# A change to a kernel

A Trainium2 kernel in raw Bass. Each change is traced through the code before it is run; then its result is given, and at the end why.

## The inputs

From the reference program:

~~~python
kernel_name = 'mk_prb_d1_jaxref_r8_3e673c'
~~~

The reference program's inputs, by name, type and shape:

~~~text
L0_attn_x: float32 [8, 512, 128]
L0_attn_ln_g: float32 [128]
L0_attn_ln_b: float32 [128]
L0_attn_combine_w: float32 [128, 256]
L0_attn_combine_b: float32 [128]
L0_attn_f_in_w: float32 [512, 128]
L0_attn_f_conv_w: float32 [256, 4]
L0_attn_f_conv_b: float32 [256]
L0_attn_f_x_w: float32 [40, 256]
L0_attn_f_dt_w: float32 [256, 8]
L0_attn_f_dt_b: float32 [256]
L0_attn_f_A_log: float32 [256, 16]
L0_attn_f_D: float32 [256]
L0_attn_f_out_w: float32 [128, 256]
L0_attn_b_in_w: float32 [512, 128]
L0_attn_b_conv_w: float32 [256, 4]
L0_attn_b_conv_b: float32 [256]
L0_attn_b_x_w: float32 [40, 256]
L0_attn_b_dt_w: float32 [256, 8]
L0_attn_b_dt_b: float32 [256]
L0_attn_b_A_log: float32 [256, 16]
L0_attn_b_D: float32 [256]
L0_attn_b_out_w: float32 [128, 256]
L0_ffn_router_w: float32 [8, 128]
L0_ffn_gate_w: float32 [8, 352, 128]
L0_ffn_up_w: float32 [8, 352, 128]
L0_ffn_down_w: float32 [8, 128, 352]
~~~

## The kernel

This version passes the check below. Parts that the changes do not touch are left out, as marked.

~~~python
import concourse.bass as bass
from concourse import mybir
from contextlib import ExitStack
F32 = mybir.dt.float32
I32 = mybir.dt.int32
U32 = mybir.dt.uint32
ALU = mybir.AluOpType
ACT = mybir.ActivationFunctionType
AX_X = mybir.AxisListType.X
P = 128
NB, L, H = 8, 512, 128
KB = L // P
NBLK = NB * KB
DI, DS, DR, NTAP = 256, 16, 8, 4
NDBC = DR + 2 * DS
G, DD = 4, 32
R = DS // G
J = DI // DD
RH = 2
NSTEP = J * R // RH
UNITS = 2 * NB
E, IF, IFP = 8, 352, 384
NCH = IFP // P
NTILE = NBLK + E - 1
EPS = 1e-5
LAST = UNITS * NSTEP
NP = 3
NA, NH = 3, 10
LEAD = 4
LATE = 2
NW, ND = 2, 2
SILU_SET, EXP_SET = "silu_and_others", "natural_log_exp_and_others"
C_ON_DVE = (LAST - 5, LAST - 3, LAST - 1)
C_ID, C_TRI, C_SEL, C_IOTA, C_THR, C_NOTFIRST, C_TILE = 0, 128, 256, 288, 296, 328, 584
C_SPREAD = C_TILE + NTILE
C_END = C_SPREAD + 4 * P
NCOL = 14
def front_step(v, k):
    return NSTEP * v + k
def fronts(m, k):
    return [v for v in range(1, UNITS) if front_step(v, k) == m]
def turns(m, k):
    return [b for b in range(1, NB) if NSTEP * 2 * b + k == m]
def ln_step(c, part):
    return part - 1 if c == 0 else 2 * (c - 1) + (0, 2, 3, 4, 5)[part]
def norms(m, part):
    return [c for c in range(NB) if ln_step(c, part) == m]
R0 = ln_step(NB - 1, 4) + 1
F0 = R0 + 20
G0 = F0 + 15 * NTILE // 4 + 17
def tiles_at(m, k, more=0):
    return [n for n in range(NTILE + more) if F0 + 15 * n // 4 + k == m]
def gather_step(b):
    return G0 + 5 * b if b >= NB - LATE else max(G0 + 5 * b, NSTEP * (2 * b + 2) + 14)
def gathers(m, k):
    return [b for b in range(NB) if gather_step(b) + k == m]
def out_step(b, k):
    s0 = NSTEP * (2 * b + 1)
    if b < NB - 1:
        return s0 + NSTEP + (12, 12, 13, 13, 12, 14, 15)[k]
    return s0 + (16, 16, 17, NSTEP + 6, 16, NSTEP + 6, NSTEP + 6)[k]
STEPS = max(LAST + 6, out_step(NB - 1, 6) + 1, gather_step(NB - 1) + 9)
def place(s):
    return s // 4, s % 2, (s // 2) % 2
def c_on_pool(m):
    return m + 1 - sum(x <= m for x in C_ON_DVE)
def c_on_dve(m):
    return sum(x <= m for x in C_ON_DVE)
def mamba_moe_kernel(nc, x, in_wT, conv_wT, x_wT, dt_wT, A_log, out_w, comb_wT, comb_b,
                     col_vectors, router_wT, gate_up, down, consts, out):
    ctx = ExitStack()
    with ctx:
        def sb(name, shape, dt=F32):
            return ctx.enter_context(nc.sbuf_tensor(name, shape, dt))
        def sem(name):
            return ctx.enter_context(nc.semaphore(name))
        def sems(name, n):
            return [sem(f"{name}{i}") for i in range(n)]
        def dram(name, shape, dt=F32):
            return nc.dram_tensor(name, shape, dt, kind="Internal").ap()
# ... lines 81 to 86 left out
        def by_batch(t, b):
            return t.rearrange("(b k p) h -> b p k h", b=NB, p=P)[b]
        cst = sb("cst", [P, C_END])
        ones = sb("ones", [P, P])
        neg_half = sb("neg_half", [P, 1])
        w_in = sb("w_in", [P, 2, NTAP + 1, DI])
        w_x = sb("w_x", [P, 2, 2, NDBC])
        w_dt = sb("w_dt", [DR, 2, DI])
        diag_D = sb("diag_D", [P, P])
        w_out = sb("w_out", [P, 2, 2, H])
# ... lines 97 to 104 left out
        rstd = sb("rstd", [P, NB, 2, KB])
        shift = sb("shift", [P, NB, 2, KB])
        xnT = sb("xnT", [P, L])
        xpad = sb("xpad", [P, L + 6])
        xi = sb("xi", [P, 2, 2, L])
        tmpA = sb("tmpA", [P, 2, L])
        tmpB = sb("tmpB", [P, 2, L])
        du = sb("du", [P, 3, L])
        zs = sb("zs", [P, 2, 2, L])
# ... lines 114 to 135 left out
        def bank(name):
            return ctx.enter_context(nc.psum_tensor(name, [P, 512], F32))
        Y, F, M = bank("y"), bank("front"), bank("moe")
        in_b = ctx.enter_context(nc.psum_tensor("in_b", [P, R + 1, L], F32))
# ... lines 140 to 142 left out
        def spread(j):
            return cst[:, C_SPREAD + j % 4 * P:C_SPREAD + (j % 4 + 1) * P]
# ... lines 145 to 150 left out
        def conv_bias(d, h):
            return cols[:, 2 * d + h:2 * d + h + 1]
        def dt_bias(d, h):
            return cols[:, 4 + 2 * d + h:5 + 2 * d + h]
        def scratch(i, n=NBLK * E):
            return gu_w[:, i // 3, :, :].rearrange("p a b -> p (a b)")[:, (i % 3) * 256:(i % 3) * 256 + n]
# ... lines 157 to 172 left out
        pe_wout, pe_xn_turned, pe_logits, pe_x_turned = sem("pe_wout"), sem("pe_xn_turned"), sem("pe_logits"), sem("pe_x_turned")
        pe_in, pe_z, pe_dbc, pe_dt = sem("pe_in"), sem("pe_z"), sem("pe_dbc"), sem("pe_dt")
        pe_first, pe_du, pe_y, pe_out = sem("pe_first"), sem("pe_du"), sem("pe_y"), sem("pe_out")
        pe_route, pe_xs, pe_gate, pe_up, pe_down = sem("pe_route"), sem("pe_xs"), sem("pe_gate"), sem("pe_up"), sem("pe_down")
        act_xnT, act_logits, act_xpad = sem("act_xnT"), sem("act_logits"), sem("act_xpad")
        act_xn, act_xn2 = sem("act_xn"), sem("act_xn2")
        act_xin, act_xi, act_z, act_zs = sem("act_xin"), sem("act_xi"), sem("act_z"), sem("act_zs")
        act_dbc, act_dt = sem("act_dbc"), sem("act_dt")
        act_exp, act_log, act_A, act_decay = sem("act_exp"), sem("act_log"), sem("act_A"), sem("act_decay")
        act_first, act_thf, act_xsT, act_ys = sem("act_first"), sem("act_thf"), sem("act_xsT"), sem("act_ys")
        act_y, act_D, act_up, act_out = sem("act_y"), sem("act_D"), sem("act_up"), sem("act_out")
        dve_const, dve_win, dve_diag, dve_wout = sem("dve_const"), sem("dve_win"), sem("dve_diag"), sem("dve_wout")
        dve_norm, dve_shift = sem("dve_norm"), sem("dve_shift")
        dve_delta, dve_du = sem("dve_delta"), sem("dve_du")
        dve_mult, dve_scan, dve_C, dve_gated = sem("dve_mult"), sem("dve_scan"), sem("dve_C"), sem("dve_gated")
        dve_sum, dve_route = sem("dve_sum"), sem("dve_route")
        dve_late = sem("dve_late")
        pool_zero, pool_rstd, pool_base, pool_fin = sem("pool_zero"), sem("pool_rstd"), sem("pool_base"), sem("pool_fin")
        pool_delta, pool_du, pool_C = sem("pool_delta"), sem("pool_du"), sem("pool_C")
        pool_gated, pool_acted, pool_sum = sem("pool_gated"), sem("pool_acted"), sem("pool_sum")
        pool_late = sem("pool_late")
        N_PREFIX = 6
        N_POS, N_TILE_EXPERT = 19, 22
        def wait_delta(e, v, h):
            if v == 0:
                e.wait_ge(dve_delta, h + 1)
            else:
                e.wait_ge(pool_delta, 2 * (v - 1) + h + 1)
        def wait_du(e, v, h):
            if v == 0:
                e.wait_ge(dve_du, h + 1)
            else:
                e.wait_ge(pool_du, 2 * (v - 1) + h + 1)
        def wait_gated(e, i):
            if i < 2 * UNITS - 1:
                e.wait_ge(pool_gated, i + 1)
            else:
                e.wait_ge(dve_gated, 1)
        def wait_sum(e, b):
            if b < NB - 1:
                e.wait_ge(pool_sum, b + 1)
            else:
                e.wait_ge(dve_sum, 1)
        def du_slot(v, h):
            return 1 + v % 2 if h else 0
        def wait_c(e, m):
            e.wait_ge(pool_C, c_on_pool(m))
            if c_on_dve(m):
                e.wait_ge(dve_C, c_on_dve(m))
        def wait_pair(e, q):
            if q == 0:
                e.wait_ge(act_first, 2)
            else:
                e.wait_ge(in_pair[q % NP], 32 * ((q - 1) // NP + 1 if q % NP else q // NP))
        def sync_program(e):
# ... lines 228 to 239 left out
            def store_norm(c):
                e.wait_ge(act_xn, c + 1)
                e.dma_start(by_batch(xn_d, c), xn[:, :, :]).then_inc(out_xn, 16)
            def store_base(c):
                e.wait_ge(pool_base, c + 1)
                e.dma_start(by_batch(base_d, c), xin[:, c % 2, :, :]).then_inc(out_base[c % 2], 16)
            def load_again(b):
                e.wait_ge(pe_x_turned, b)
                e.dma_start(xn2[:, :, :], by_batch(x, b)).then_inc(in_again, 16)
            def store_dbc(v):
                e.wait_ge(act_dbc, v + 1)
                if v >= 2:
                    e.wait_ge(in_bc[v % 2], 32 * (v // 2))
                e.dma_start(dbc_d[v % 2], dbc[:, :]).then_inc(out_dbc, 16)
            def load_bc(v):
                k = v % 2
                e.wait_ge(out_dbc, 16 * (v + 1))
                if v == 1:
                    e.wait_ge(dve_win, 4)
                if v >= 2:
                    e.wait_ge(dve_mult, NSTEP * (v - 1))
                    wait_c(e, NSTEP * (v - 1) - 1)
                for dst, row in ((B_rep, DR), (C_rep, DR + DS)):
                    e.dma_start(dst[:, k, :, :].rearrange("p r t -> p (r t)"),
                                dbc_d[k, row:row + DS, :].rearrange("(g r) t -> g (r t)", g=G)
                                .unsqueeze(0).broadcast_to([DD, G, R * L])).then_inc(in_bc[k], 16)
            def load_pair(v, p):
                q = 4 * v + p
                wait_delta(e, v, p // 2)
                if q >= NP:
                    e.wait_ge(act_decay, 4 * (q - NP) + 4)
                for j in range(2):
                    c = (2 * p + j) % 4 * DD
                    e.dma_start(delta_rep[:, q % NP, j, :], tmpA[c:c + DD, p // 2, :]
                                .unsqueeze(1).broadcast_to([DD, G, L])).then_inc(in_pair[q % NP], 16)
# ... lines 275 to 279 left out
            def clear_sorted(n):
                w = min(KB, NTILE - n)
                if n == 0:
                    e.wait_ge(pool_zero, 1)
                e.dma_start(flat[:, n:n + w, :],
                            up_f[:, :, :].rearrange("p a c -> p (a c)")[:, 0:w * H].rearrange(
                                "p (n h) -> p n h", h=H)).then_inc(out_clear, 16)
            for m in range(STEPS):
# ... lines 288 to 298 left out
                    store_dbc(v)
                for v in fronts(m, -9):
                    load_bc(v)
                for v in fronts(m, -6):
                    load_pair(v, 0)
                for v in fronts(m, -5):
                    load_pair(v, 1)
                for v in fronts(m, -2):
                    load_pair(v, 2)
                if s == 2 and u < UNITS:
                    load_pair(u, 3)
                for c in norms(m, 1):
                    store_norm(c)
                for c in norms(m, 2):
                    store_base(c)
                if s == NSTEP - 2 and u % 2 == 1:
                    b = u // 2
# ... lines 316 to 322 left out
                        dst = out if b >= NB - LATE else attn_d
                        e.dma_start(by_batch(dst, b), base_in[:, :, :]).then_inc(out_attn, 16)
                for c in range(NB):
                    if R0 + 2 + 2 * c == m:
                        e.wait_ge(out_xn, 16 * (c + 1))
                        if c >= 2:
                            e.wait_ge(out_sort[c % 2], 64 * (c // 2))
# ... lines 330 to 367 left out
            for k in range(2):
                e.wait_ge(out_fin[k], 16 * (NB - LATE) // 2)
        def tensor_program(e):
            def turn_xn(c):
                e.wait_ge(act_xn, c + 1)
                if c == 0:
                    e.wait_ge(act_first, 2)
                else:
                    e.wait_ge(act_logits, c)
                for k in range(KB):
                    i = e.transpose(M[:, k * P:(k + 1) * P], xn[:, k, :], ident)
                i.then_inc(pe_xn_turned, 1)
            def router(c):
                e.wait_ge(act_xnT, c + 1)
                for k in range(KB):
                    i = e.matmul(M[:, k * E:(k + 1) * E], xnT[:, k * P:(k + 1) * P], rw[:, :], start=True, stop=True)
                i.then_inc(pe_logits, 1)
            def turn_x(b):
                e.wait_ge(act_xn2, b + 1)
                if b == 0:
                    e.wait_ge(in_front, 64)
                else:
                    e.wait_ge(act_z, 2 * (2 * b - 1) + 2)
                    if b >= 2:
                        e.wait_ge(act_out, b - 1)
                for k in range(KB):
                    i = e.transpose(F[:, k * P:(k + 1) * P], xn2[:, k, :], ident)
                i.then_inc(pe_x_turned, 1)
            def in_proj(v, h, part):
                b, d = divmod(v, 2)
                if part:
                    pass
                elif h and v:
                    e.wait_ge(act_xin, 2 * v - 1)
                elif d == 0 and h == 0:
                    e.wait_ge(act_xpad, b + 1)
                    if v == 0:
                        e.wait_ge(dve_win, 2)
                elif v:
                    if v == 1:
                        e.wait_ge(dve_win, 4)
                    e.wait_ge(act_z, 2 * (v - 1) + 2)
                for k in range(2 * part, 2 * part + 2):
                    at = k if d == 0 else 2 * (NTAP - 1) - k
                    i = e.matmul((M if v == 0 and h else F)[:, :], w_in[:, d, k, h * P:(h + 1) * P], xpad[:, at:at + L],
                                 start=(k == 0), stop=(k == NTAP - 1))
                if part:
                    i.then_inc(pe_in, 1)
            def z_proj(v, h):
                b, d = divmod(v, 2)
                if h:
                    e.wait_ge(act_z, 2 * v + 1)
                elif v:
                    e.wait_ge(act_dt, 2 * v + 2)
                else:
                    e.wait_ge(act_first, 2)
                e.matmul(F[:, :], w_in[:, d, NTAP, h * P:(h + 1) * P], xpad[:, 3:3 + L],
                         start=True, stop=True).then_inc(pe_z, 1)
            def x_proj(v):
                d = v % 2
                e.wait_ge(act_xi, 2 * v + 2)
                if v == 0:
                    e.wait_ge(in_rest, 112)
                for h in range(2):
                    i = e.matmul(F[0:NDBC, :], w_x[:, d, h, :], xi[:, v % 2, h, :], start=(h == 0), stop=(h == 1))
                i.then_inc(pe_dbc, 1)
            def dt_proj(v, h):
                d = v % 2
                if h and v:
                    e.wait_ge(act_dt, 2 * v + 1)
                else:
                    e.wait_ge(act_dbc, v + 1)
                e.matmul((M if v == 0 and h else F)[:, :], w_dt[:, d, h * P:(h + 1) * P], dbc[0:DR, :], start=True, stop=True).then_inc(pe_dt, 1)
            def spread_du(v, j):
                wait_du(e, v, j // 4)
                if J * v + j >= 2:
                    e.wait_ge(dve_scan, 2 * (J * v + j - 1))
                e.matmul(in_b[:, R * (j % 2), :], spread(j), du[:, du_slot(v, j // 4), :],
                         start=True, stop=True).then_inc(pe_du, 1)
            def first_pair():
                e.wait_ge(in_back, 48)
                wait_delta(e, 0, 0)
                e.wait_ge(act_dt, 2)
                for j in range(2):
                    e.matmul((F, M)[j][:, :], spread(j), tmpA[:, 0, :], start=True, stop=True).then_inc(pe_first, 1)
            def first_skip():
                e.wait_ge(dve_diag, 1)
                e.wait_ge(dve_wout, 1)
                e.matmul(Y[:, :], diag_D[:, :], xi[:, 0, 0, :], start=True, stop=False, skip_group_check=True)
            def sum_states(u, p, rh):
                m = NSTEP * u + 4 * p
                if m and p % 2 == 0 and rh == 0:
                    e.wait_ge(act_D, 2 * u + p // 2)
                wait_c(e, m + 2 + rh)
                for r in range(RH):
                    for w in range(2):
                        c = (2 * p + w) % 4
                        i = e.matmul(Y[c * DD:(c + 1) * DD, :], sel, hs[:, (m + 2 * w + rh) % NH, r * L:(r + 1) * L],
                                     start=False, stop=(rh == 1 and r == RH - 1), skip_group_check=True)
                if rh:
                    i.then_inc(pe_y, 1)
            def bias_mm(b):
                if b < NB - 1:
                    e.wait_ge(act_z, 2 * (2 * b + 3) + 2)
                else:
                    e.wait_ge(act_out, NB - 1)
                if b == 0:
                    e.wait_ge(dve_const, 1)
                e.matmul(F[:, :].rearrange("p (k h) -> p k h", k=KB), ones[0:1, :],
                         comb_bias[:, :].unsqueeze(1).broadcast_to([1, KB, H]),
                         start=True, stop=False, skip_group_check=True)
            def out_mm(b, q):
                wait_gated(e, 4 * b + q)
                for k in range(KB):
                    i = e.matmul(F[:, k * H:(k + 1) * H], yg[:, q // 2, q % 2, k * P:(k + 1) * P],
                                 w_out[:, q // 2, q % 2, :], start=False, stop=(q == 3), skip_group_check=True)
                i.then_inc(pe_out, 1)
# ... lines 485 to 490 left out
            for d in range(2):
                for h in range(2):
                    i = e.matmul(Y[:, (2 * d + h) * H:(2 * d + h + 1) * H], outw_t[:, d, h * P:(h + 1) * P],
                                 combw_t[:, d, :], start=True, stop=True)
            i.then_inc(pe_wout, 1)
            x_proj(0)
            dt_proj(0, 0)
            dt_proj(0, 1)
            first_pair()
            spread_du(0, 0)
            first_skip()
            for m in range(STEPS):
                u, s = divmod(m, NSTEP)
                if m % 2 and m + 1 < LAST:
# ... lines 505 to 528 left out
                if m >= 8 and m - 8 < LAST and (m - 8) % 4 == 0:
                    u2, s2 = divmod(m - 8, NSTEP)
                    sum_states(u2, s2 // 4, 1)
                for c in norms(m, 2):
                    turn_xn(c)
                for c in norms(m, 3):
                    router(c)
                for b in turns(m, -17):
                    turn_x(b)
                if m < 2:
                    z_proj(0, m)
                for v in fronts(m, -15):
                    in_proj(v, 0, 0)
                for v in fronts(m, -14):
                    in_proj(v, 0, 1)
                for v in fronts(m, -13):
                    in_proj(v, 1, 0)
                for v in fronts(m, -12):
                    in_proj(v, 1, 1)
                for v in fronts(m, -11):
                    x_proj(v)
# ... lines 550 to 586 left out
        def scalar_program(e):
# ... lines 588 to 591 left out
            e.dma_start(combw_t, comb_wT).then_inc(in_rest, 16)
            e.dma_start(rw[:, :], router_wT).then_inc(in_rest, 16)
            e.dma_start(comb_bias[:, :], comb_b).then_inc(in_rest, 16)
            def normalize(dst, src, c, i, done):
                for k in range(KB):
                    o = e.activation(dst[:, k, :], src[:, k, :], ACT.Identity, scale=rstd[:, c, i, k:k + 1],
                                     bias=shift[:, c, i, k:k + 1])
                o.then_inc(done, 1)
            def norm_one(c):
                e.wait_ge(dve_shift, min(c, 1) + 1)
                e.wait_ge(in_x[c % 2], 16 * (c // 2 + 1))
                if c:
                    e.wait_ge(out_xn, 16 * c)
                    e.wait_ge(pe_xn_turned, c)
                    e.wait_ge(pool_base, c)
                normalize(xn, xin[:, c % 2, :, :], c, 0, act_xn)
            def norm_two(b):
                e.wait_ge(dve_shift, min(b, 1) + 1)
                if b == 0:
                    e.wait_ge(in_x[0], 16)
                else:
                    e.wait_ge(in_again, 16 * b)
                normalize(xn2, xn2 if b else xin[:, 0, :, :], b, 1, act_xn2)
            def turned_xn(c):
                e.wait_ge(pe_xn_turned, c + 1)
                e.copy(xnT[:, :], M[:, :]).then_inc(act_xnT, 1)
            def keep_logits(c):
                e.wait_ge(pe_logits, c + 1)
                e.copy(logits[:, c * KB:(c + 1) * KB, :].rearrange("p k e -> p (k e)"),
                       M[:, 0:KB * E]).then_inc(act_logits, 1)
            def turned_x(b):
                e.wait_ge(pe_x_turned, b + 1)
                if b == 0:
                    e.wait_ge(dve_const, 4)
                    e.wait_ge(in_front, 64)
                if b:
                    e.wait_ge(pe_z, 2 * (2 * b - 1) + 2)
                e.activation(xpad[:, 3:3 + L], F[:, :], ACT.Identity,
                             scale=cols[:, 12:13], bias=cols[:, 13:14]).then_inc(act_xpad, 1)
            def first_xi(h):
                e.wait_ge(pe_in, h + 1)
                e.activation(xi[:, 0, h, :], (F, M)[h][:, :], ACT.Silu, bias=conv_bias(0, h)).then_inc(act_xi, 1)
            def keep_xi(v, h):
                e.wait_ge(pe_in, 2 * v + h + 1)
                if v >= 2:
                    e.wait_ge(act_D, 2 * (v - 2) + 1)
                    wait_du(e, v - 2, 1)
                e.activation(xi[:, v % 2, h, :], F[:, :], ACT.Identity, bias=conv_bias(v % 2, h)).then_inc(act_xin, 1)
            def keep_z(v, h):
                e.wait_ge(pe_z, 2 * v + h + 1)
                if v >= 2:
                    wait_gated(e, 2 * (v - 2) + h)
                e.copy(zs[:, v % 2, h, :], F[:, :]).then_inc(act_z, 1)
            def silu(v):
                if v < UNITS:
                    e.wait_ge(act_xin, 2 * v)
                    t = xi[:, v % 2, :, :]
                    e.activation(t, t, ACT.Silu).then_inc(act_xi, 2)
                e.wait_ge(act_z, 2 * (v - 1) + 2)
                t = zs[:, (v - 1) % 2, :, :]
                e.activation(t, t, ACT.Silu).then_inc(act_zs, 2)
            def dbc_out(v):
                e.wait_ge(pe_dbc, v + 1)
                if v >= 1:
                    e.wait_ge(out_dbc, 16 * v)
                    e.wait_ge(pe_dt, 2 * v)
                e.copy(dbc[:, :], F[0:NDBC, :]).then_inc(act_dbc, 1)
            def dt_out(v, h):
                e.wait_ge(pe_dt, 2 * v + h + 1)
                if v >= 1:
                    wait_pair(e, 4 * (v - 1) + 2 * h)
                    wait_pair(e, 4 * (v - 1) + 2 * h + 1)
                t = M if v == 0 and h else F
                e.activation(tmpA[:, h, :], t[:, :], ACT.Relu, bias=dt_bias(v % 2, h))
                e.activation(tmpB[:, h, :], t[:, :], ACT.Abs, bias=dt_bias(v % 2, h)).then_inc(act_dt, 1)
            def softplus(v):
                e.wait_ge(act_dt, 2 * v + 2)
                e.activation(tmpB[:, :, :], tmpB[:, :, :], ACT.Exp, scale=-1.0).then_inc(act_exp, 1)
                e.wait_ge(act_exp, v + 1)
                for h in range(2):
                    e.activation(tmpB[:, h, :], tmpB[:, h, :], ACT.Ln, bias=1.0).then_inc(act_log, 1)
            def next_y(i):
                u, h = divmod(i, 2)
                e.wait_ge(pe_y, 2 * i + 2)
                if u >= 2:
                    e.wait_ge(pe_out, i - 3)
                e.copy(yg[:, u % 2, h, :], Y[:, :]).then_inc(act_y, 1)
                u, h = divmod(i + 1, 2)
                e.wait_ge(act_y, i + 1)
                e.wait_ge(act_xi, i + 2)
                e.activation(Y[:, :], xi[:, u % 2, h, :], ACT.Copy,
                             scale=cols[:, 8 + 2 * (u % 2) + h:9 + 2 * (u % 2) + h]).then_inc(act_D, 1)
            def decay(m):
                u, s = divmod(m, NSTEP)
                p, rh, jj = place(s)
                q, d = 4 * u + p, u % 2
                if s % 4 == 0:
                    wait_pair(e, q)
                if m == 0:
                    e.wait_ge(act_A, 2)
                    e.wait_ge(dve_const, 5)
                if m >= 2 * NA and m % 2 == 0:
                    e.wait_ge(dve_scan, m - 2 * NA + 2)
                src = delta_rep[:, q % NP, jj, 1:L] if d == 0 else delta_rep[:, q % NP, jj, 0:L - 1]
                for r in range(RH * rh, RH * rh + RH):
                    i = e.activation(dA[:, m // 2 % NA, r * L + 1:(r + 1) * L], src, ACT.Exp,
                                     scale=A_sb[:, d, 2 * p + jj, r:r + 1])
                i.then_inc(act_decay, 1)
            e.preload_act_table_set(SILU_SET)
            norm_two(0)
            turned_x(0)
            first_xi(0)
# ... lines 704 to 708 left out
            e.mul(A_sb[:, :, :, :], A_sb[:, :, :, :], -1.0).then_inc(act_A, 1)
            dbc_out(0)
            dt_out(0, 0)
            dt_out(0, 1)
            softplus(0)
            for j in range(2):
                e.wait_ge(pe_first, j + 1)
                e.copy(delta_rep[:, 0, j, :], (F, M)[j][:, :]).then_inc(act_first, 1)
            for m in range(LEAD):
                decay(m)
            for m in range(STEPS):
                if m < 2:
                    keep_z(0, m)
                for b in turns(m, -16):
                    turned_x(b)
                for v in fronts(m, -13):
                    keep_xi(v, 0)
                for v in range(1, UNITS + 1):
                    if front_step(v, -11) == m:
                        e.preload_act_table_set(SILU_SET)
                        if v < UNITS:
                            keep_xi(v, 1)
# ... lines 731 to 734 left out
                    dbc_out(v)
                for v in fronts(m, -9):
                    dt_out(v, 0)
                for v in fronts(m, -8):
                    dt_out(v, 1)
                    softplus(v)
                for v in fronts(m, -6):
                    keep_z(v, 0)
                for v in fronts(m, -5):
                    keep_z(v, 1)
                for c in norms(m, 3):
                    turned_xn(c)
                for c in norms(m, 4):
                    keep_logits(c)
                if m % 8 == 5 and 0 <= m // 8 - 1 < 2 * UNITS - 1:
                    next_y(m // 8 - 1)
# ... lines 751 to 771 left out
                if m == F0 + 6:
                    e.wait_ge(pe_xs, 1)
                    e.copy(xsT[:, 0, :], M[:, IFP:IFP + P]).then_inc(act_xsT, 1)
                for n in tiles_at(m, 9):
                    if (m + 11) % NSTEP:
                        e.preload_act_table_set(SILU_SET)
                    e.wait_ge(pe_gate, n + 1)
                    e.wait_ge(pe_xs, min(n + 2, NTILE))
                    if n >= 3:
                        e.wait_ge(pe_down, n - 2)
# ... lines 782 to 788 left out
                    decay(m + LEAD)
                for c in norms(m, 1):
                    norm_one(c)
                for b in turns(m, -18):
                    norm_two(b)
        def vector_program(e):
            def moments_of(first, n, rows, done):
                mom = moments[:, first:first + n, :, :]
                for k in range(n * KB):
                    o = e.bn_stats(stats[:, k, :], rows[:, k, :])
                o.then_inc(dve_norm, 1)
                e.wait_ge(dve_norm, done + 1)
                for k in range(n * KB):
                    o = e.bn_aggr(moments[:, first + k // KB, k % KB, :], stats[:, k, :])
                o.then_inc(dve_norm, 1)
                e.wait_ge(dve_norm, done + 2)
                e.tensor_scalar(rstd[:, first:first + n, 0, :], mom[:, :, :, 1], EPS, None, ALU.add).then_inc(dve_norm, 1)
                e.wait_ge(dve_norm, done + 3)
                e.scalar_tensor_tensor(rstd[:, first:first + n, 1, :], rstd[:, first:first + n, 0, :], EPS,
                                       mom[:, :, :, 1], ALU.mult, ALU.add).then_inc(dve_norm, 1)
            def shifts(first, n):
                e.wait_ge(pool_rstd, min(first, 1) + 1)
                for i in range(2):
                    o = e.scalar_tensor_tensor(shift[:, first:first + n, i, :], rstd[:, first:first + n, i, :], -1.0,
                                               moments[:, first:first + n, :, 0], ALU.mult, ALU.mult)
                o.then_inc(dve_shift, 1)
# ... lines 815 to 845 left out
            def times_C(m):
                u, s = divmod(m, NSTEP)
                p, rh, jj = place(s)
                e.wait_ge(dve_scan, m + 1)
                e.tensor_tensor(hs[:, m % NH, :], hs[:, m % NH, :],
                                C_rep[:, u % 2, RH * rh:RH * rh + RH, :].rearrange("p r t -> p (r t)"),
                                ALU.mult).then_inc(dve_C, 1)
            def last_gate():
                u, h = UNITS - 1, 1
                e.wait_ge(pe_y, 4 * UNITS)
                e.wait_ge(pe_out, 4 * (u // 2))
                e.tensor_tensor(yg[:, u % 2, h, :], Y[:, :], zs[:, u % 2, h, :], ALU.mult).then_inc(dve_gated, 1)
            def last_out():
                e.wait_ge(pe_out, 4 * NB)
                e.wait_ge(dve_late, 1)
                e.tensor_tensor(base_in[:, :, :].rearrange("p k h -> p (k h)"), F[:, :],
                                base_in[:, :, :].rearrange("p k h -> p (k h)"), ALU.add).then_inc(dve_sum, 1)
            def route():
# ... lines 864 to 919 left out
                e.wait_ge(dve_route, 21)
                e.tensor_scalar(ej_i[:, :], tmp[:, 0:NTILE], float(E - 1), None, ALU.min).then_inc(dve_route, 1)
            e.memset(ones[:, :], 1.0).then_inc(dve_const, 1)
            e.memset(neg_half[:, :], -0.5).then_inc(dve_const, 1)
            e.memset(xpad[:, 0:NTAP - 1], 0.0).then_inc(dve_const, 1)
            e.memset(xpad[:, L + NTAP - 1:], 0.0).then_inc(dve_const, 1)
            e.memset(dA[:, :, 0:R * L + 1:L], 0.0).then_inc(dve_const, 1)
            e.wait_ge(in_x[0], 16)
            moments_of(0, 1, xin[:, 0, :, :], 0)
            shifts(0, 1)
            def fold_conv(d):
                e.tensor_tensor(w_in[:, d, 0:NTAP, :],
                                inw_t[:, d, 0:DI].unsqueeze(1).broadcast_to([P, NTAP, DI]),
                                cwb[:, d, :, :], ALU.mult).then_inc(dve_win, 1)
                e.tensor_copy(w_in[:, d, NTAP, :], inw_t[:, d, DI:2 * DI]).then_inc(dve_win, 1)
# ... lines 935 to 938 left out
            fold_conv(1)
            e.wait_ge(in_all_x, 16)
            moments_of(1, NB - 1, x_rest, 4)
            e.wait_ge(pe_wout, 1)
            e.tensor_copy(w_out[:, :, :, :].rearrange("p d h o -> p (d h o)"), Y[:, :]).then_inc(dve_wout, 1)
            shifts(1, NB - 1)
            for h in range(2):
                e.wait_ge(act_log, h + 1)
                e.tensor_tensor(tmpA[:, h, :], tmpA[:, h, :], tmpB[:, h, :], ALU.add).then_inc(dve_delta, 1)
                e.wait_ge(dve_delta, h + 1)
                e.wait_ge(act_xi, h + 1)
                e.tensor_tensor(du[:, du_slot(0, h), :], tmpA[:, h, :], xi[:, 0, h, :], ALU.mult).then_inc(dve_du, 1)
            for m in range(STEPS):
                u, s = divmod(m, NSTEP)
                if m == LAST + 1:
                    b = NB - 1
                    e.wait_ge(in_gather[b % 2], 64 * (b // 2 + 1))
                    e.wait_ge(in_base, 16 * (b + 1))
# ... lines 957 to 972 left out
                    if m % 2 and x in (m - 1, m):
                        times_C(x)
        def gpsimd_program(e):
            def inverse_root(first, n):
                e.wait_ge(dve_norm, 4 * min(first, 1) + 4)
                if first == 0:
                    e.wait_ge(dve_const, 2)
                r = rstd[:, first:first + n, :, :].rearrange("p c i k -> p (c i k)")
                e.tensor_tensor(r, r, neg_half[:, :].broadcast_to([P, n * 2 * KB]), ALU.pow).then_inc(pool_rstd, 1)
            def add_base(c):
                e.wait_ge(act_xn, c + 1)
                if c == 0:
                    e.wait_ge(act_xn2, 1)
                e.tensor_tensor(xin[:, c % 2, :, :], xin[:, c % 2, :, :], xn[:, :, :], ALU.add).then_inc(pool_base, 1)
            inverse_root(0, 1)
            e.memset(up_f[:, :, :], 0.0).then_inc(pool_zero, 1)
            inverse_root(1, NB - 1)
            for m in range(STEPS):
                u, s = divmod(m, NSTEP)
                for c in norms(m, 1):
                    add_base(c)
                for h in range(2):
                    for v in fronts(m, -7 + h):
                        e.wait_ge(act_log, 2 * v + h + 1)
                        e.tensor_tensor(tmpA[:, h, :], tmpA[:, h, :], tmpB[:, h, :], ALU.add).then_inc(pool_delta, 1)
                        e.wait_ge(pool_delta, 2 * (v - 1) + h + 1)
                        e.wait_ge(act_xi, 2 * v + h + 1)
# ... lines 1000 to 1024 left out
                        e.tensor_tensor(t, t, xnT[:, :], ALU.add).then_inc(pool_sum, 1)
                for c in range(NB):
                    for k in range(KB):
                        if R0 + 3 + 2 * c + k // 2 == m:
                            if k == 0:
                                e.wait_ge(in_sort[c % 2], 16 * (c // 2 + 1))
                            if c == 0 and k == 0:
# ... lines 1032 to 1072 left out
def shape_constants():
# ... lines 1074 to 1080 left out
    c[:, C_NOTFIRST:C_NOTFIRST + E * NBLK] = np.tile(np.arange(NBLK) > 0, E)
# ... lines 1082 to 1084 left out
def kernel(**inputs):
# ... lines 1086 to 1089 left out
    def both(name, lay):
        return np.ascontiguousarray(np.stack([lay(a[f"L0_attn_{d}_{name}"]) for d in "fb"]))
    def halves(v):
        return v.reshape(2, P).T
# ... lines 1094 to 1119 left out
    for name, v in arrays.items():
        v = np.ascontiguousarray(v)
        fed["in_" + name] = v
        args.append(nc.dram_tensor("in_" + name, v.shape, mybir.dt.from_np(v.dtype), kind="ExternalInput").ap())
    out = nc.dram_tensor("out_0", (NBLK * P, H), F32, kind="ExternalOutput").ap()
# ... lines 1125 to 1128 left out
~~~

## The check

Each version is built for the chip and then run in the instruction-level simulator with its race detector on. The run must end, and the outputs must be finite and agree with the reference within bounds. A version can fail by a data race, a semaphore race, a deadlock, NaN or inf, wrong values, a read of memory that it has not written, or a refusal by the build. The simulator fills memory that was never written with NaN and refuses most reads of bytes that still belong to an earlier tile.

## Change 1, to the kernel above

~~~diff
--- before.py
+++ after.py
@@ -42,22 +42,22 @@
 def turns(m, k):
     return [b for b in range(1, NB) if NSTEP * 2 * b + k == m]
 def ln_step(c, part):
-    return part - 1 if c == 0 else 2 * (c - 1) + (0, 2, 3, 4, 5)[part]
+    return 3 * c + (-3, 0, 1, 2, 3, 4, 5)[part]
 def norms(m, part):
     return [c for c in range(NB) if ln_step(c, part) == m]
-R0 = ln_step(NB - 1, 4) + 1
-F0 = R0 + 20
+R0 = ln_step(NB - 1, 6) + 1
+F0 = R0 + 17
 G0 = F0 + 15 * NTILE // 4 + 17
 def tiles_at(m, k, more=0):
     return [n for n in range(NTILE + more) if F0 + 15 * n // 4 + k == m]
 def gather_step(b):
-    return G0 + 5 * b if b >= NB - LATE else max(G0 + 5 * b, NSTEP * (2 * b + 2) + 14)
+    return G0 + 5 * b - 1 if b >= NB - LATE else max(G0 + 5 * b, NSTEP * (2 * b + 2) + 14)
 def gathers(m, k):
     return [b for b in range(NB) if gather_step(b) + k == m]
 def out_step(b, k):
     s0 = NSTEP * (2 * b + 1)
     if b < NB - 1:
-        return s0 + NSTEP + (12, 12, 13, 13, 12, 14, 15)[k]
+        return s0 + NSTEP + (11, 11, 12, 12, 11, 13, 14)[k]
     return s0 + (16, 16, 17, NSTEP + 6, 16, NSTEP + 6, NSTEP + 6)[k]
 STEPS = max(LAST + 6, out_step(NB - 1, 6) + 1, gather_step(NB - 1) + 9)
 def place(s):
@@ -88,7 +88,6 @@
             return t.rearrange("(b k p) h -> b p k h", b=NB, p=P)[b]
         cst = sb("cst", [P, C_END])
         ones = sb("ones", [P, P])
-        neg_half = sb("neg_half", [P, 1])
         w_in = sb("w_in", [P, 2, NTAP + 1, DI])
         w_x = sb("w_x", [P, 2, 2, NDBC])
         w_dt = sb("w_dt", [DR, 2, DI])
@@ -175,7 +174,7 @@
         pe_first, pe_du, pe_y, pe_out = sem("pe_first"), sem("pe_du"), sem("pe_y"), sem("pe_out")
         pe_route, pe_xs, pe_gate, pe_up, pe_down = sem("pe_route"), sem("pe_xs"), sem("pe_gate"), sem("pe_up"), sem("pe_down")
         act_xnT, act_logits, act_xpad = sem("act_xnT"), sem("act_logits"), sem("act_xpad")
-        act_xn, act_xn2 = sem("act_xn"), sem("act_xn2")
+        act_rstd, act_xn, act_xn2 = sem("act_rstd"), sem("act_xn"), sem("act_xn2")
         act_xin, act_xi, act_z, act_zs = sem("act_xin"), sem("act_xi"), sem("act_z"), sem("act_zs")
         act_dbc, act_dt = sem("act_dbc"), sem("act_dt")
         act_exp, act_log, act_A, act_decay = sem("act_exp"), sem("act_log"), sem("act_A"), sem("act_decay")
@@ -187,7 +186,7 @@
         dve_mult, dve_scan, dve_C, dve_gated = sem("dve_mult"), sem("dve_scan"), sem("dve_C"), sem("dve_gated")
         dve_sum, dve_route = sem("dve_sum"), sem("dve_route")
         dve_late = sem("dve_late")
-        pool_zero, pool_rstd, pool_base, pool_fin = sem("pool_zero"), sem("pool_rstd"), sem("pool_base"), sem("pool_fin")
+        pool_zero, pool_base, pool_fin = sem("pool_zero"), sem("pool_base"), sem("pool_fin")
         pool_delta, pool_du, pool_C = sem("pool_delta"), sem("pool_du"), sem("pool_C")
         pool_gated, pool_acted, pool_sum = sem("pool_gated"), sem("pool_acted"), sem("pool_sum")
         pool_late = sem("pool_late")
@@ -299,17 +298,17 @@
                     store_dbc(v)
                 for v in fronts(m, -9):
                     load_bc(v)
+                for v in fronts(m, -7):
+                    load_pair(v, 0)
                 for v in fronts(m, -6):
-                    load_pair(v, 0)
-                for v in fronts(m, -5):
                     load_pair(v, 1)
                 for v in fronts(m, -2):
                     load_pair(v, 2)
                 if s == 2 and u < UNITS:
                     load_pair(u, 3)
-                for c in norms(m, 1):
+                for c in norms(m, 2):
                     store_norm(c)
-                for c in norms(m, 2):
+                for c in norms(m, 3):
                     store_base(c)
                 if s == NSTEP - 2 and u % 2 == 1:
                     b = u // 2
@@ -323,7 +322,7 @@
                         dst = out if b >= NB - LATE else attn_d
                         e.dma_start(by_batch(dst, b), base_in[:, :, :]).then_inc(out_attn, 16)
                 for c in range(NB):
-                    if R0 + 2 + 2 * c == m:
+                    if R0 + 2 + 3 * c // 2 == m:
                         e.wait_ge(out_xn, 16 * (c + 1))
                         if c >= 2:
                             e.wait_ge(out_sort[c % 2], 64 * (c // 2))
@@ -371,7 +370,7 @@
             def turn_xn(c):
                 e.wait_ge(act_xn, c + 1)
                 if c == 0:
-                    e.wait_ge(act_first, 2)
+                    e.wait_ge(act_z, 2)
                 else:
                     e.wait_ge(act_logits, c)
                 for k in range(KB):
@@ -415,13 +414,13 @@
                     i.then_inc(pe_in, 1)
             def z_proj(v, h):
                 b, d = divmod(v, 2)
-                if h:
+                if v == 0:
+                    e.wait_ge(act_first, h + 1)
+                elif h:
                     e.wait_ge(act_z, 2 * v + 1)
-                elif v:
+                else:
                     e.wait_ge(act_dt, 2 * v + 2)
-                else:
-                    e.wait_ge(act_first, 2)
-                e.matmul(F[:, :], w_in[:, d, NTAP, h * P:(h + 1) * P], xpad[:, 3:3 + L],
+                e.matmul((M if v == 0 and h else F)[:, :], w_in[:, d, NTAP, h * P:(h + 1) * P], xpad[:, 3:3 + L],
                          start=True, stop=True).then_inc(pe_z, 1)
             def x_proj(v):
                 d = v % 2
@@ -444,12 +443,11 @@
                     e.wait_ge(dve_scan, 2 * (J * v + j - 1))
                 e.matmul(in_b[:, R * (j % 2), :], spread(j), du[:, du_slot(v, j // 4), :],
                          start=True, stop=True).then_inc(pe_du, 1)
-            def first_pair():
+            def first_pair(j):
                 e.wait_ge(in_back, 48)
                 wait_delta(e, 0, 0)
-                e.wait_ge(act_dt, 2)
-                for j in range(2):
-                    e.matmul((F, M)[j][:, :], spread(j), tmpA[:, 0, :], start=True, stop=True).then_inc(pe_first, 1)
+                e.wait_ge(act_dt, j + 1)
+                e.matmul((F, M)[j][:, :], spread(j), tmpA[:, 0, :], start=True, stop=True).then_inc(pe_first, 1)
             def first_skip():
                 e.wait_ge(dve_diag, 1)
                 e.wait_ge(dve_wout, 1)
@@ -496,8 +494,9 @@
             x_proj(0)
             dt_proj(0, 0)
             dt_proj(0, 1)
-            first_pair()
+            first_pair(0)
             spread_du(0, 0)
+            first_pair(1)
             first_skip()
             for m in range(STEPS):
                 u, s = divmod(m, NSTEP)
@@ -529,21 +528,25 @@
                 if m >= 8 and m - 8 < LAST and (m - 8) % 4 == 0:
                     u2, s2 = divmod(m - 8, NSTEP)
                     sum_states(u2, s2 // 4, 1)
-                for c in norms(m, 2):
+                for c in norms(m, 3):
                     turn_xn(c)
-                for c in norms(m, 3):
+                for c in norms(m, 5):
                     router(c)
-                for b in turns(m, -17):
+                for b in turns(m, -18):
                     turn_x(b)
-                if m < 2:
-                    z_proj(0, m)
+                if m == 0:
+                    z_proj(0, 0)
+                    z_proj(0, 1)
+                for v in fronts(m, -16):
+                    if v > 1:
+                        in_proj(v, 0, 0)
                 for v in fronts(m, -15):
-                    in_proj(v, 0, 0)
+                    if v == 1:
+                        in_proj(v, 0, 0)
+                    in_proj(v, 0, 1)
                 for v in fronts(m, -14):
-                    in_proj(v, 0, 1)
+                    in_proj(v, 1, 0)
                 for v in fronts(m, -13):
-                    in_proj(v, 1, 0)
-                for v in fronts(m, -12):
                     in_proj(v, 1, 1)
                 for v in fronts(m, -11):
                     x_proj(v)
@@ -592,6 +595,12 @@
             e.dma_start(combw_t, comb_wT).then_inc(in_rest, 16)
             e.dma_start(rw[:, :], router_wT).then_inc(in_rest, 16)
             e.dma_start(comb_bias[:, :], comb_b).then_inc(in_rest, 16)
+            def inverse_root(first, n):
+                e.wait_ge(dve_norm, 4 * min(first, 1) + 4)
+                r = rstd[:, first:first + n, :, :].rearrange("p c i k -> p (c i k)")
+                e.activation(r, r, ACT.Ln).then_inc(act_rstd, 1)
+                e.wait_ge(act_rstd, 2 * min(first, 1) + 1)
+                e.activation(r, r, ACT.Exp, scale=-0.5).then_inc(act_rstd, 1)
             def normalize(dst, src, c, i, done):
                 for k in range(KB):
                     o = e.activation(dst[:, k, :], src[:, k, :], ACT.Identity, scale=rstd[:, c, i, k:k + 1],
@@ -622,7 +631,7 @@
             def turned_x(b):
                 e.wait_ge(pe_x_turned, b + 1)
                 if b == 0:
-                    e.wait_ge(dve_const, 4)
+                    e.wait_ge(dve_const, 3)
                     e.wait_ge(in_front, 64)
                 if b:
                     e.wait_ge(pe_z, 2 * (2 * b - 1) + 2)
@@ -641,7 +650,7 @@
                 e.wait_ge(pe_z, 2 * v + h + 1)
                 if v >= 2:
                     wait_gated(e, 2 * (v - 2) + h)
-                e.copy(zs[:, v % 2, h, :], F[:, :]).then_inc(act_z, 1)
+                e.copy(zs[:, v % 2, h, :], (M if v == 0 and h else F)[:, :]).then_inc(act_z, 1)
             def silu(v):
                 if v < UNITS:
                     e.wait_ge(act_xin, 2 * v)
@@ -664,12 +673,11 @@
                 t = M if v == 0 and h else F
                 e.activation(tmpA[:, h, :], t[:, :], ACT.Relu, bias=dt_bias(v % 2, h))
                 e.activation(tmpB[:, h, :], t[:, :], ACT.Abs, bias=dt_bias(v % 2, h)).then_inc(act_dt, 1)
-            def softplus(v):
-                e.wait_ge(act_dt, 2 * v + 2)
-                e.activation(tmpB[:, :, :], tmpB[:, :, :], ACT.Exp, scale=-1.0).then_inc(act_exp, 1)
-                e.wait_ge(act_exp, v + 1)
-                for h in range(2):
-                    e.activation(tmpB[:, h, :], tmpB[:, h, :], ACT.Ln, bias=1.0).then_inc(act_log, 1)
+            def softplus(v, h):
+                e.wait_ge(act_dt, 2 * v + h + 1)
+                e.activation(tmpB[:, h, :], tmpB[:, h, :], ACT.Exp, scale=-1.0).then_inc(act_exp, 1)
+                e.wait_ge(act_exp, 2 * v + h + 1)
+                e.activation(tmpB[:, h, :], tmpB[:, h, :], ACT.Ln, bias=1.0).then_inc(act_log, 1)
             def next_y(i):
                 u, h = divmod(i, 2)
                 e.wait_ge(pe_y, 2 * i + 2)
@@ -689,7 +697,7 @@
                     wait_pair(e, q)
                 if m == 0:
                     e.wait_ge(act_A, 2)
-                    e.wait_ge(dve_const, 5)
+                    e.wait_ge(dve_const, 4)
                 if m >= 2 * NA and m % 2 == 0:
                     e.wait_ge(dve_scan, m - 2 * NA + 2)
                 src = delta_rep[:, q % NP, jj, 1:L] if d == 0 else delta_rep[:, q % NP, jj, 0:L - 1]
@@ -697,6 +705,8 @@
                     i = e.activation(dA[:, m // 2 % NA, r * L + 1:(r + 1) * L], src, ACT.Exp,
                                      scale=A_sb[:, d, 2 * p + jj, r:r + 1])
                 i.then_inc(act_decay, 1)
+            e.preload_act_table_set(EXP_SET)
+            inverse_root(0, 1)
             e.preload_act_table_set(SILU_SET)
             norm_two(0)
             turned_x(0)
@@ -709,22 +719,28 @@
             e.mul(A_sb[:, :, :, :], A_sb[:, :, :, :], -1.0).then_inc(act_A, 1)
             dbc_out(0)
             dt_out(0, 0)
+            softplus(0, 0)
             dt_out(0, 1)
-            softplus(0)
             for j in range(2):
                 e.wait_ge(pe_first, j + 1)
                 e.copy(delta_rep[:, 0, j, :], (F, M)[j][:, :]).then_inc(act_first, 1)
-            for m in range(LEAD):
+                if j == 0:
+                    for m in range(2):
+                        decay(m)
+                    softplus(0, 1)
+            for m in range(2, LEAD):
                 decay(m)
+            inverse_root(1, NB - 1)
             for m in range(STEPS):
-                if m < 2:
-                    keep_z(0, m)
-                for b in turns(m, -16):
+                if m == 0:
+                    keep_z(0, 0)
+                    keep_z(0, 1)
+                for b in turns(m, -17):
                     turned_x(b)
-                for v in fronts(m, -13):
+                for v in fronts(m, -14):
                     keep_xi(v, 0)
                 for v in range(1, UNITS + 1):
-                    if front_step(v, -11) == m:
+                    if front_step(v, -12) == m:
                         e.preload_act_table_set(SILU_SET)
                         if v < UNITS:
                             keep_xi(v, 1)
@@ -735,16 +751,17 @@
                     dbc_out(v)
                 for v in fronts(m, -9):
                     dt_out(v, 0)
+                    softplus(v, 0)
                 for v in fronts(m, -8):
                     dt_out(v, 1)
-                    softplus(v)
+                    softplus(v, 1)
                 for v in fronts(m, -6):
                     keep_z(v, 0)
                 for v in fronts(m, -5):
                     keep_z(v, 1)
-                for c in norms(m, 3):
+                for c in norms(m, 4):
                     turned_xn(c)
-                for c in norms(m, 4):
+                for c in norms(m, 6):
                     keep_logits(c)
                 if m % 8 == 5 and 0 <= m // 8 - 1 < 2 * UNITS - 1:
                     next_y(m // 8 - 1)
@@ -773,7 +790,7 @@
                     e.wait_ge(pe_xs, 1)
                     e.copy(xsT[:, 0, :], M[:, IFP:IFP + P]).then_inc(act_xsT, 1)
                 for n in tiles_at(m, 9):
-                    if (m + 11) % NSTEP:
+                    if (m + 12) % NSTEP:
                         e.preload_act_table_set(SILU_SET)
                     e.wait_ge(pe_gate, n + 1)
                     e.wait_ge(pe_xs, min(n + 2, NTILE))
@@ -789,7 +806,7 @@
                     decay(m + LEAD)
                 for c in norms(m, 1):
                     norm_one(c)
-                for b in turns(m, -18):
+                for b in turns(m, -19):
                     norm_two(b)
         def vector_program(e):
             def moments_of(first, n, rows, done):
@@ -807,7 +824,7 @@
                 e.scalar_tensor_tensor(rstd[:, first:first + n, 1, :], rstd[:, first:first + n, 0, :], EPS,
                                        mom[:, :, :, 1], ALU.mult, ALU.add).then_inc(dve_norm, 1)
             def shifts(first, n):
-                e.wait_ge(pool_rstd, min(first, 1) + 1)
+                e.wait_ge(act_rstd, 2 * min(first, 1) + 2)
                 for i in range(2):
                     o = e.scalar_tensor_tensor(shift[:, first:first + n, i, :], rstd[:, first:first + n, i, :], -1.0,
                                                moments[:, first:first + n, :, 0], ALU.mult, ALU.mult)
@@ -920,7 +937,6 @@
                 e.wait_ge(dve_route, 21)
                 e.tensor_scalar(ej_i[:, :], tmp[:, 0:NTILE], float(E - 1), None, ALU.min).then_inc(dve_route, 1)
             e.memset(ones[:, :], 1.0).then_inc(dve_const, 1)
-            e.memset(neg_half[:, :], -0.5).then_inc(dve_const, 1)
             e.memset(xpad[:, 0:NTAP - 1], 0.0).then_inc(dve_const, 1)
             e.memset(xpad[:, L + NTAP - 1:], 0.0).then_inc(dve_const, 1)
             e.memset(dA[:, :, 0:R * L + 1:L], 0.0).then_inc(dve_const, 1)
@@ -939,17 +955,20 @@
             fold_conv(1)
             e.wait_ge(in_all_x, 16)
             moments_of(1, NB - 1, x_rest, 4)
-            e.wait_ge(pe_wout, 1)
-            e.tensor_copy(w_out[:, :, :, :].rearrange("p d h o -> p (d h o)"), Y[:, :]).then_inc(dve_wout, 1)
-            shifts(1, NB - 1)
-            for h in range(2):
+            def delta_du(h):
                 e.wait_ge(act_log, h + 1)
                 e.tensor_tensor(tmpA[:, h, :], tmpA[:, h, :], tmpB[:, h, :], ALU.add).then_inc(dve_delta, 1)
                 e.wait_ge(dve_delta, h + 1)
                 e.wait_ge(act_xi, h + 1)
                 e.tensor_tensor(du[:, du_slot(0, h), :], tmpA[:, h, :], xi[:, 0, h, :], ALU.mult).then_inc(dve_du, 1)
+            delta_du(0)
+            e.wait_ge(pe_wout, 1)
+            e.tensor_copy(w_out[:, :, :, :].rearrange("p d h o -> p (d h o)"), Y[:, :]).then_inc(dve_wout, 1)
             for m in range(STEPS):
                 u, s = divmod(m, NSTEP)
+                if m == 2:
+                    delta_du(1)
+                    shifts(1, NB - 1)
                 if m == LAST + 1:
                     b = NB - 1
                     e.wait_ge(in_gather[b % 2], 64 * (b // 2 + 1))
@@ -973,26 +992,18 @@
                     if m % 2 and x in (m - 1, m):
                         times_C(x)
         def gpsimd_program(e):
-            def inverse_root(first, n):
-                e.wait_ge(dve_norm, 4 * min(first, 1) + 4)
-                if first == 0:
-                    e.wait_ge(dve_const, 2)
-                r = rstd[:, first:first + n, :, :].rearrange("p c i k -> p (c i k)")
-                e.tensor_tensor(r, r, neg_half[:, :].broadcast_to([P, n * 2 * KB]), ALU.pow).then_inc(pool_rstd, 1)
             def add_base(c):
                 e.wait_ge(act_xn, c + 1)
                 if c == 0:
                     e.wait_ge(act_xn2, 1)
                 e.tensor_tensor(xin[:, c % 2, :, :], xin[:, c % 2, :, :], xn[:, :, :], ALU.add).then_inc(pool_base, 1)
-            inverse_root(0, 1)
             e.memset(up_f[:, :, :], 0.0).then_inc(pool_zero, 1)
-            inverse_root(1, NB - 1)
             for m in range(STEPS):
                 u, s = divmod(m, NSTEP)
-                for c in norms(m, 1):
+                for c in norms(m, 2):
                     add_base(c)
                 for h in range(2):
-                    for v in fronts(m, -7 + h):
+                    for v in fronts(m, -8 + h):
                         e.wait_ge(act_log, 2 * v + h + 1)
                         e.tensor_tensor(tmpA[:, h, :], tmpA[:, h, :], tmpB[:, h, :], ALU.add).then_inc(pool_delta, 1)
                         e.wait_ge(pool_delta, 2 * (v - 1) + h + 1)
@@ -1025,7 +1036,7 @@
                         e.tensor_tensor(t, t, xnT[:, :], ALU.add).then_inc(pool_sum, 1)
                 for c in range(NB):
                     for k in range(KB):
-                        if R0 + 3 + 2 * c + k // 2 == m:
+                        if R0 + 3 + (3 * c + k) // 2 == m:
                             if k == 0:
                                 e.wait_ge(in_sort[c % 2], 16 * (c // 2 + 1))
                             if c == 0 and k == 0:
~~~

### Trace

1. Hunks in order.
- `ln_step`: `3*c + (-3,0,1,2,3,4,5)[part]`. R0 = 21+5+1 = 27 (was 18), F0 = 44 (was 38). Late `gather_step` and `out_step` (b<7) come one step earlier.
- `neg_half` and `pool_rstd` go, `act_rstd` is added.
- Sync: `load_pair` 0 and 1 at -7 and -6, `store_norm` at part 2, `store_base` at part 3, sort loads at `R0+2+3*c//2`.
- PE: `turn_xn(0)` waits `act_z>=2`; `z_proj(0,1)` writes M; `first_pair` is split per j; `turn_xn` at part 3, `router` at part 5, `turn_x` at -18, `in_proj` one step earlier.
- ACT: `inverse_root` by Ln and Exp on `rstd`; `dve_const` waits 3 and 4; `keep_z(0,1)` reads M; `softplus` per half; prologue and steps moved.
- DVE: `shifts` waits `act_rstd`; `delta_du(1)` and `shifts(1,7)` move to m = 2.
- Pool: `inverse_root` removed; `add_base` at part 2; delta at -8+h; sort step `(3c+k)//2`.

2. Constants. NSTEP = 8*4//2 = 16, UNITS = 16, LAST = 256, NTILE = 39. G0 = 44+146+17 = 207; gather_step(6) = 236 and gather_step(7) = 241, both before the DVE wait at LAST+1 = 257.

3. `dve_const`. The memsets now count ones 1, xpad 2 and 3, dA 4. `turned_x` needs both xpad memsets (3), `decay(0)` needs dA (4), `bias_mm` needs ones (1). All match; the removed Pool wait of 2 served only `neg_half`.

4. `inverse_root` on ACT. It waits `dve_norm>=4` (first = 0) or 8 (first = 1), the last increments of each `moments_of`. Ln gives `act_rstd` 1 or 3, the wait before Exp is 1 or 3, and Exp gives 2 or 4, which `shifts` awaits. exp(-0.5 ln r) is r^-0.5, and r = var+EPS is positive; slot 1 is EPS*r + var, also positive. The Trainium skill, ScalarE: Activation LUTs, states that one set holds both exp and ln, and that is EXP_SET. The `normalize` reads of `rstd` wait `dve_shift`, which follows `act_rstd`. Both operands are SBUF fp32.

5. Prologue cycle test. ACT: `dt_out(0,0)` (act_dt 1), `softplus(0,0)` (act_exp 1, act_log 1), `dt_out(0,1)` (act_dt 2). DVE `delta_du(0)` waits act_log 1 and gives dve_delta 1. PE `first_pair(0)` waits dve_delta 1 and act_dt 1 before overwriting F, whose readers were the Relu and Abs of `dt_out(0,0)`. `first_pair(1)` waits act_dt 2 before overwriting M. ACT copies F (act_first 1), runs `decay(0)` and `decay(1)`, then `softplus(0,1)`, then copies M. `place(0)` and `place(1)` give jj = 0, so only slot j = 0 is read.

6. Is `decay(0)` ordered after the copy into `delta_rep[:,0,0,:]`? It calls `wait_pair(e, 0)` since `s % 4 == 0`, and for q = 0 that is `e.wait_ge(act_first, 2)`. The diff does not touch `wait_pair`. In the new order `decay(0)` sits inside `if j == 0:`, after only the first copy. `act_first` is incremented at one printed place, the `e.copy(delta_rep[:, 0, j, :], ...).then_inc(act_first, 1)` of this loop. At `decay(0)` it can reach only 1.

7. The second increment is the j = 1 copy, which ACT issues later in its own stream, after `decay(0)`, `decay(1)` and `softplus(0,1)`. The Trainium skill, PSUM — Partial Sum Buffer, states that the ScalarE queue is strict FIFO. So the copy cannot pass the wait in front of it, and the wait for 2 is never met. The name `act_first` has no other writer in the printed lines. ACT lines 704 to 708 are left out; they precede the loop and belong to the passing version, where the waits for 2 match exactly two copies, so a third increment there is not supported. ACT blocks for ever at `decay(0)`, on every schedule.

8. Spread of the stall. PE `z_proj(0,0)` at m = 0 passes with act_first 1, but `z_proj(0,1)` waits for 2 and blocks. DVE `delta_du(1)` needs act_log 2, which comes behind the stuck wait. The DVE scan lines are left out, but `act_decay` never rises. Sync stops at its first wait on ACT output. No engine completes.

9. Can a race come before the stall? Accesses that run up to that point:
- `first_pair(0)` writes F after act_dt 1, closed in step 5.
- `spread_du(0,0)` waits dve_du 1.
- `first_pair(1)` reads `tmpA[:,0]` after dve_delta 1; ACT writes only `tmpA[:,1]` then.
- `softplus(0,0)` works on `tmpB[:,0]` with act_dt 1 and act_exp 1 between its same-engine steps. `dt_out(0,1)` writes the h = 1 halves, disjoint from the DVE reads of h = 0.
- DVE copies Y to `w_out` after pe_wout; `first_skip` waits dve_wout 1 before writing Y.
- `z_proj(0,0)` overwrites F after act_first 1, the completion of the copy out of F.
- `delta_du(0)` reads `tmpA[:,0]` written by Relu, covered through act_dt 1, act_exp 1 and act_log 1.
- PSUM banks: ACT reads F while PE writes M or `in_b`, which are different tensors.
None of these is unordered.

10. Remaining places, briefly.
- Bank M in the norm chain: `turn_xn(c)` at 3c+2, `turned_xn` at 3c+3, `router` at 3c+4, `keep_logits` at 3c+5. `turn_xn(c+1)` also falls at 3c+5 and waits act_logits c+1, given by ACT in that step. `router(c)` precedes it on PE, so no cycle forms.
- `turn_xn(0)` waits act_z 2, the copy of M by `keep_z(0,1)`, which is the right guard.
- `norm_one(c)` at 3c waits pe_xn_turned c (step 3c-1), pool_base c and out_xn 16c (step 3c-2), all earlier. `norm_one(1)` at 3 needs dve_shift 2, given at DVE step 2.
- `softplus(v,h)` counts: two act_exp per unit, wait 2v+h+1, consistent.
- Pool delta for h runs at -8+h, after `softplus(v,0)` at -9 and `softplus(v,1)` at -8. `load_pair(v,0)` at -7 waits on it.
- `in_proj(1,0,0)` stays at step 1 and waits act_z 2 from step 0.
- The sort and `out_step` moves depend on left-out lines of sync_program and gpsimd_program and lie far behind the stall.

11. Weighing. No new operand looks illegal, so the build should go through. The counts for `dve_const`, `act_rstd` and `act_exp` agree, and no race is found before the first decay. The self-wait `act_first>=2` in `decay(0)`, placed before the copy that would supply the second increment, is certain on every schedule and is met in the prologue. The forecast is a deadlock.

Verdict before the run: it deadlocks (chance of passing: 2 in 100).

### Result

The version deadlocked.

~~~text
DeadlockException: Deadlock detected!
simulate(): machine quiescent with 13 timeline(s) still parked — deadlock:
  Core 0: ACT waits for an instruction of its own.
  Core 0: ACT is stuck at I-4460 (EventSemaphore, just before kernel.py:705): act_first (Sem170) is 1 and must be >= 2. ACT I-4470 (TensorCopy, kernel.py:726) would add 1, but comes 7 instructions after this wait, on the same engine.
  Core 0: PL is stuck at I-7780 (EventSemaphore, just before kernel.py:1075): dve_scan (Sem187) is 0 and must be >= 1. DVE I-6808 (TensorScalarPtr, kernel.py:859) would add 2, but comes 1 instruction after I-6807, where DVE is stuck; 128 more instructions would add to it.
  Core 0: SP is stuck at I-71 (DMACopy, kernel.py:272): dve_delta (Sem184) is 1 and must be >= 2. DVE I-6810 (TensorTensor, kernel.py:960) would add 1, but comes 2 instructions after I-6807, where DVE is stuck.
  Core 0: DVE is stuck at I-6807 (EventSemaphore, just before kernel.py:859): act_decay (Sem169) is 0 and must be >= 2. ACT I-4462 (Activation, kernel.py:705) would add 1, but comes 2 instructions after I-4460, where ACT is stuck; 255 more instructions would add to it.
  Core 0: PE is stuck at I-1977 (Matmult, kernel.py:423): act_first (Sem170) is 1 and must be >= 2. ACT I-4470 (TensorCopy, kernel.py:726) would add 1, but comes 7 instructions after I-4460, where ACT is stuck.
~~~

## Trying a fix

Steps 6 and 7 found it: ACT I-4460 is the wait for `act_first` 2 in `decay(0)`, and I-4470, seven instructions later, is the second copy. A repair that keeps the new order can await 1 for slot 0 and 2 for slot 1, inside `decay` only.

~~~diff
--- before.py
+++ after.py
@@ -694,5 +694,8 @@
                 p, rh, jj = place(s)
                 q, d = 4 * u + p, u % 2
-                if s % 4 == 0:
+                if q == 0:
+                    if s % 2 == 0:
+                        e.wait_ge(act_first, jj + 1)
+                elif s % 4 == 0:
                     wait_pair(e, q)
                 if m == 0:
~~~

`decay(0)` now awaits the one copy already issued, and `decay(2)` awaits the second before it reads slot 1. That releases `act_decay` 2 for DVE, then `softplus(0, 1)`, `delta_du(1)` and the `act_first` 2 of PE. `wait_pair` stays whole for `dt_out`. The risk lies in what the stall hid: the one-step moves, bank F and M reuse and the sort schedule, which rest partly on left-out lines. The printed counts agree. Chance of passing: 82 in 100.

The patched version passed the check.

The run confirms that the waits of 1 and 2 let ACT through and that no hidden fault shows in the simulator; the patched version was not run on a chip. The patch cures the fault and gives up no part of the change: `decay(0)` and `decay(1)` still stand before `softplus(0, 1)` and the second copy. The one run does not prove each moved step by itself. The printed lines show no second place to mend.

## Why change 1 failed

The rule is that a wait cannot be met by an increment behind it on its own engine. The order comes from the code; the Trainium skill, PSUM — Partial Sum Buffer, gives ScalarE's queue as strict FIFO. Before the change, the wait of `decay(0)` stood after both copies, so both increments were already issued. A chip would hang at the same wait (not run).

The trace in hindsight. Steps 6 and 7 decided it and hold. The numbers of steps 2, 3, 4 and 10 recount correctly. Step 8 is false in "Sync stops at its first wait on ACT output": the message has SP stuck on `dve_delta`, which DVE increments. Step 1 is false in saying that the late `gather_step` comes one step earlier: it is one step earlier only against G0, and G0 moves from 201 to 207, so gather_step(6) goes from 231 to 236. Its "`in_proj` one step earlier" is also false for `in_proj(1, 0, 0)`, which stays at step 1, as step 10 says. None of these errors touches the verdict. Step 7 leaned on left-out ACT lines holding no further `act_first` increment; the value 1 in the message settles that. Step 10 left the sort and `out_step` moves open; the patched version keeps them and passes the simulator.

To carry over. When work is moved earlier on an engine, recount every wait inside the moved calls, helper waits such as `wait_pair` included. Of the increments that this engine itself issues, only those before the new position can count towards the wait.
